# A change to a kernel

A Trainium2 kernel in Tile for eight cores. Each change is traced through the code before it is run; then its result is given, and at the end why.

## The inputs

From the reference program:

~~~python
kernel_name = 'mk_adaln_d1_jaxref_r8_333ef6'
~~~

The reference program's inputs, by name, type and shape, before any split over the cores:

~~~text
L0_attn_x: bfloat16 [16, 256, 128]
L0_attn_A_log: bfloat16 [64]
L0_attn_WB: bfloat16 [64, 128]
L0_attn_bB: bfloat16 [64]
L0_attn_WC: bfloat16 [64, 128]
L0_attn_bC: bfloat16 [64]
L0_attn_Wd: bfloat16 [1, 128]
L0_attn_bd: bfloat16 [1]
L0_attn_Wo: bfloat16 [128, 64]
L0_attn_bo: bfloat16 [128]
L0_ffn_centroids: bfloat16 [64, 128]
L0_ffn_expert_biases: bfloat16 [64]
L0_ffn_Ws_up: bfloat16 [128, 64]
L0_ffn_Ws_down: bfloat16 [64, 128]
L0_ffn_W_up: bfloat16 [64, 128, 64]
L0_ffn_W_down: bfloat16 [64, 64, 128]
L0_c: bfloat16 [16, 128]
L0_wmod: bfloat16 [128, 768]
~~~

## The kernel

This version passes the check below.

~~~python
import concourse.bass as bass
import concourse.tile as tile
from concourse import mybir
from concourse.masks import make_identity
from concourse.libnrt import PhysicalAddress, get_dma_mask_from_physical, logical_to_physical_core_id
F32 = mybir.dt.float32
BF16 = mybir.dt.bfloat16
ACT = mybir.ActivationFunctionType
ALU = mybir.AluOpType
AX = mybir.AxisListType
EPS_LN = 1e-5
EPS = 1e-6
def input_shard_spec():
    ax = ("core_a", "core_b", "hbm")
    return {"L0_attn_x": (ax, None, None), "L0_c": (ax, None)}
def kernel(tc, ins, outs):
    nc = tc.nc
    V, S, G, T = nc.vector, nc.scalar, nc.gpsimd, nc.tensor
    x = ins["L0_attn_x"]
    out = outs[0]
    ET = mybir.EngineType
    with (
        tc.tile_pool(name="w", bufs=1) as wp,
        tc.tile_pool(name="a", bufs=1) as ap,
        tc.tile_pool(name="dram", bufs=1, space=bass.MemoryType.DRAM) as dp,
        tc.tile_pool(name="pu", bufs=2, space=bass.MemoryType.PSUM) as pu,
        tc.tile_pool(name="px", bufs=1, space=bass.MemoryType.PSUM) as px,
        tc.tile_pool(name="pm", bufs=2, space=bass.MemoryType.PSUM) as pm,
        nc.allow_non_contiguous_dma("small weights"),
        tc.manual_schedule(engines={ET.PE, ET.Activation, ET.DVE, ET.Pool, ET.SP}),
    ):
        def sb(shape, dt, name):
            return wp.tile(shape, dt, name=name)
        def col(name):
            return ins[name].rearrange("(n o) -> n o", o=1)
        x_sb = sb([128, 2, 2, 128], BF16, "x_sb")
        xv = x.rearrange("b (c p j) d -> b p c (j d)", c=2, j=2)
        cT = sb([128, 2], BF16, "cT")
        wmod = sb([128, 768], BF16, "wmod")
        wstk = sb([128, 128], BF16, "wstk")
        wo = sb([128, 64], BF16, "wo")
        eb1 = sb([1, 64], BF16, "eb1")
        wsu = sb([128, 64], BF16, "wsu")
        wsd = sb([64, 128], BF16, "wsd")
        wup = sb([128, 64, 64], BF16, "wup")
        wdn = sb([128, 32, 128], BF16, "wdn")
        wdn_src = ins["L0_ffn_W_down"].rearrange("(q a) f d -> (a f) q d", a=2)
        wup_src = ins["L0_ffn_W_up"].rearrange("e d f -> d e f")
        cWd, cbd, cA, cbB, cbo = (sb([128, 1], BF16, n) for n in ("cWd", "cbd", "cA", "cbB", "cbo"))
        def twice(t):
            return t.rearrange("(b p) ... -> b p ...", b=2)
        for b in range(2):
            (nc.sync if b == 0 else nc.gpsimd).dma_start(out=x_sb[b * 64:(b + 1) * 64].rearrange("p c j d -> p c (j d)"), in_=xv[b])
        nc.scalar.dma_start(out=cT[:], in_=ins["L0_c"].rearrange("b d -> d b"))
        nc.scalar.dma_start(out=wmod[:], in_=ins["L0_wmod"][:, :])
        nc.sync.dma_start(out=wstk[0:64, :], in_=ins["L0_attn_WB"][:, :])
        nc.sync.dma_start(out=wstk[64:128, :], in_=ins["L0_ffn_centroids"][:, :])
        nc.sync.dma_start(out=cWd[:], in_=ins["L0_attn_Wd"].rearrange("o n -> n o"))
        nc.sync.dma_start(out=cbd[:], in_=ins["L0_attn_bd"].rearrange("(o n) -> o n", o=1).to_broadcast([128, 1]))
        for a in range(2):
            nc.sync.dma_start(out=cA[a * 64:(a + 1) * 64, :], in_=col("L0_attn_A_log"))
        nc.sync.dma_start(out=wo[:], in_=ins["L0_attn_Wo"][:, :])
        for a in range(2):
            nc.sync.dma_start(out=cbB[a * 64:(a + 1) * 64, :], in_=col("L0_attn_bB"))
        nc.sync.dma_start(out=cbo[:], in_=col("L0_attn_bo"))
        nc.sync.dma_start(out=eb1[:], in_=ins["L0_ffn_expert_biases"].rearrange("(o n) -> o n", o=1))
        nc.sync.dma_start(out=wsu[:], in_=ins["L0_ffn_Ws_up"][:, :])
        nc.sync.dma_start(out=wsd[:], in_=ins["L0_ffn_Ws_down"][:, :])
        for i in range(4):
            nc.sync.dma_start(out=wup[:, i * 16:(i + 1) * 16, :], in_=wup_src[:, i * 16:(i + 1) * 16, :])
        for i in range(2):
            nc.sync.dma_start(out=wdn[:, i * 16:(i + 1) * 16, :], in_=wdn_src[:, i * 16:(i + 1) * 16, :])
        S.preload_act_table_set("silu_and_others")
        idf = sb([128, 128], F32, "idf")
        make_identity(nc, idf[:])
        junk = sb([128, 512], BF16, "junk")
        V.memset(junk[:], 0.0)
        lneps = sb([128, 1], F32, "lneps")
        V.memset(lneps[:], -13.815510557964274)
        tiny = sb([128, 1], F32, "tiny")
        V.memset(tiny[:], 1e-12)
        mhalf = sb([128, 2], F32, "mhalf")
        V.memset(mhalf[:], -0.5)
        ones64 = sb([64, 64], BF16, "ones64")
        V.memset(ones64[:], 1.0)
        ones1 = sb([1, 128], BF16, "ones1")
        V.memset(ones1[:], 1.0)
        cum = ap.tile([128, 257], F32, name="cum")
        V.memset(cum[:, 0:1], 0.0)
        idb = sb([128, 128], BF16, "idb")
        V.tensor_copy(out=idb[:], in_=idf[:])
        warm_ps = px.tile([128, 512], F32, name="warm_ps", tag="y0")
        def warm(n, cols=512, t=None):
            t = warm_ps if t is None else t
            for _ in range(n):
                T.matmul(t[:, 0:cols], lhsT=junk[:, 0:128], rhs=junk[:, 0:cols], start=True, stop=True)
        warm(9)
        st1 = sb([128, 2, 2, 6], F32, "st1")
        mv1 = sb([128, 2, 2, 2], F32, "mv1")
        r1 = sb([128, 2, 2], F32, "r1")
        def stats(src, st, mv, r, c):
            for j in range(2):
                V.bn_stats(out=st[:, c, j, :], in_=src(j))
            for j in range(2):
                V.bn_aggr(out=mv[:, c, j, :], in_=st[:, c, j, :])
            V.tensor_scalar(out=r[:, c, :], in0=mv[:, c, :, 1], scalar1=EPS_LN, scalar2=None, op0=ALU.add)
            G.tensor_tensor(out=r[:, c, :], in0=r[:, c, :], in1=mhalf[:], op=ALU.pow)
        sc = sb([128, 2], F32, "sc")
        S.activation(sc[:], cT[:], ACT.Silu)
        S.preload_act_table_set("softplus")
        h1 = [[sb([128, 128], F32, f"h1{c}{j}") for j in range(2)] for c in range(2)]
        h1T = [[sb([128, 64, 2], F32, f"h1T{c}{b}") for b in range(2)] for c in range(2)]
        hl = sb([128, 4], BF16, "hl")
        mod = sb([128, 6, 2], F32, "mod")
        ca1 = sb([128, 2], F32, "ca1")
        mb = [pu.tile([128, 2, 512], F32, name=f"mb{b}", tag="up") for b in range(2)]
        h1T_ps = [[mb[b][:, 0, 0:128].rearrange("p (j t) -> p j t", j=2) for b in range(2)], None]
        wt_ps = px.tile([128, 128], BF16, name="wt_ps", tag="y1")
        mod_ps = pm.tile([128, 6, 2], F32, name="mod_ps", tag="m")
        wbT = sb([128, 64], F32, "wbT")
        cen2 = sb([128, 2, 64], F32, "cen2")
        wdr = sb([128, 64], F32, "wdr")
        def norm1(c):
            for j in range(2):
                V.tensor_scalar(out=h1[c][j][:], in0=x_sb[:, c, j, :], scalar1=mv1[:, c, j, 0:1], scalar2=r1[:, c, j:j + 1],
                                op0=ALU.subtract, op1=ALU.mult)
        def tr1(c):
            if c == 1:
                t = [pm.tile([128, 2, 64], F32, name=f"h1p{b}", tag="m") for b in range(2)]
                h1T_ps[1] = [t[0][:], t[1][:]]
            for b in range(2):
                for j in range(2):
                    T.transpose(h1T_ps[c][b][:, j], h1[c][j][b * 64:(b + 1) * 64, :], idf[b * 64:(b + 1) * 64, b * 64:(b + 1) * 64])
        def evac1(c):
            V.tensor_scalar(out=h1T[c][0][:].rearrange("p t j -> p j t"), in0=h1T_ps[c][0],
                            scalar1=ca1[:, 0:1], scalar2=mod[:, 0, 0:1], op0=ALU.mult, op1=ALU.add)
            S.activation(h1T[c][1][:].rearrange("p t j -> p j t"), h1T_ps[c][1], ACT.Identity,
                         bias=mod[:, 0, 1:2], scale=ca1[:, 1:2])
        stats(lambda j: x_sb[:, 0, j, :], st1, mv1, r1, 0)
        V.tensor_copy(out=hl[:, 0:2], in_=sc[:])
        V.tensor_sub(out=hl[:, 2:4], in0=sc[:], in1=hl[:, 0:2])
        stats(lambda j: x_sb[:, 1, j, :], st1, mv1, r1, 1)
        T.transpose(wt_ps[:], wstk[:], idb[:])
        S.copy(out=wbT[:], in_=wt_ps[:, 0:64])
        for i in (1, 0, 2, 3, 4, 5):
            for k in range(2):
                T.matmul(mod_ps[:, i, :], lhsT=wmod[:, i * 128:(i + 1) * 128], rhs=hl[:, 2 * k:2 * k + 2], start=(k == 0), stop=(k == 1))
        S.activation(ca1[:], mod_ps[:, 1, :], ACT.Identity, bias=1.0)
        S.copy(out=mod[:], in_=mod_ps[:])
        norm1(0)
        G.tensor_copy(out=wdr[:], in_=cWd[:].to_broadcast([128, 64]))
        colf = sb([128, 3], F32, "colf")
        G.tensor_copy(out=colf[:, 0:1], in_=cbd[:])
        tr1(0)
        warm(2, 256)
        evac1(0)
        Ap = sb([128, 1], F32, "Ap")
        S.activation(Ap[:], cA[:], ACT.Softplus)
        norm1(1)
        db = pu.tile([128, 2, 512], F32, name="db", tag="up")
        dl_ps, bt_ps = db[:, 0, 0:256], db[:, 1, 0:256]
        dlt = ap.tile([128, 256], F32, name="dlt")
        cs = [slice(c * 128, (c + 1) * 128) for c in range(2)]
        def proj(dst, w, c):
            for b in range(2):
                T.matmul(dst[b * 64:(b + 1) * 64, cs[c]], lhsT=w[:], rhs=h1T[c][b][:].rearrange("p t j -> p (t j)"),
                         start=True, stop=True)
        proj(dl_ps, wdr, 0)
        tr1(1)
        warm(3, 256)
        S.activation(dlt[:, cs[0]], dl_ps[:, cs[0]], ACT.Softplus, bias=colf[:, 0:1])
        evac1(1)
        proj(dl_ps, wdr, 1)
        S.activation(dlt[:, cs[1]], dl_ps[:, cs[1]], ACT.Softplus, bias=colf[:, 0:1])
        S.preload_act_table_set("exp_and_others")
        A = sb([128, 1], F32, "A")
        Ah = sb([128, 1], F32, "Ah")
        cb1 = sb([128, 2], F32, "cb1")
        G.tensor_scalar(out=cb1[:], in0=mod[:, 4, :], scalar1=1.0, scalar2=None, op0=ALU.add)
        gm = mod[:].rearrange("p (h i) b -> p h i b", h=2)[:, :, 2, :]
        gs = sb([128, 2, 2], F32, "gs")
        G.tensor_scalar(out=gs[:], in0=gm, scalar1=0.0, scalar2=2.0, op0=ALU.is_ge, op1=ALU.mult)
        G.tensor_scalar(out=gs[:], in0=gs[:], scalar1=-1.0, scalar2=None, op0=ALU.add)
        gx = sb([128, 2, 2], F32, "gx")
        G.tensor_tensor(out=gx[:], in0=gs[:], in1=gm, op=ALU.mult)
        G.tensor_scalar(out=gx[:], in0=gx[:], scalar1=0.25, scalar2=None, op0=ALU.max)
        gt = sb([128, 2, 2], F32, "gt")
        G.tensor_tensor(out=gt[:], in0=gs[:], in1=gx[:], op=ALU.mult)
        wos = sb([128, 2, 64], F32, "wos")
        for b in range(2):
            G.tensor_scalar(out=wos[:, b, :], in0=wo[:], scalar1=gt[:, 0, b:b + 1], scalar2=None, op0=ALU.mult)
        G.tensor_copy(out=colf[:, 2:3], in_=cbo[:])
        gabo = sb([128, 2], F32, "gabo")
        G.tensor_scalar(out=gabo[:], in0=gt[:, 0, :], scalar1=colf[:, 2:3], scalar2=None, op0=ALU.mult)
        G.tensor_copy(out=colf[:, 1:2], in_=cbB[:])
        bcol = sb([128, 2, 2, 64], F32, "bcol")
        G.tensor_copy(out=bcol[:, 0], in_=gabo[:].unsqueeze(2).to_broadcast([128, 2, 64]))
        G.tensor_copy(out=bcol[:, 1], in_=gt[:, 1, :].unsqueeze(2).to_broadcast([128, 2, 64]))
        woT_ps = pm.tile([128, 128], F32, name="woT_ps", tag="m")
        T.transpose(woT_ps[:], wos[:].rearrange("p b n -> p (b n)"), idf[:])
        proj(bt_ps, wbT, 1)
        proj(bt_ps, wbT, 0)
        gb_ps = pm.tile([128, 128], F32, name="gb_ps", tag="m")
        T.matmul(gb_ps[:], lhsT=bcol[:, 1].rearrange("p b t -> p (b t)"), rhs=idf[:], start=True, stop=True)
        def a_t(nm):
            return [ap.tile([128, 128], F32, name=f"{nm}{c}") for c in range(2)]
        th, E_, Ct, C2, t1, t2, rd, z, ss = (a_t(n) for n in ("th", "E_", "Ct", "C2", "t1", "t2", "rd", "z", "ss"))
        Q = [ap.tile([128, 64, 2], F32, name=f"Q{c}") for c in range(2)]
        V.tensor_tensor_scan(out=cum[:, 1:129], data0=dlt[:, cs[0]], data1=dlt[:, cs[0]],
                             initial=0.0, op0=ALU.add, op1=ALU.bypass)
        V.tensor_scalar(out=A[:], in0=Ap[:], scalar1=-1.0, scalar2=None, op0=ALU.mult)
        V.tensor_scalar(out=Ah[:], in0=Ap[:], scalar1=-0.5, scalar2=None, op0=ALU.mult)
        V.tensor_tensor_scan(out=cum[:, 129:257], data0=dlt[:, cs[1]], data1=dlt[:, cs[1]],
                             initial=cum[:, 128:129], op0=ALU.add, op1=ALU.bypass)
        iA = sb([128, 1], F32, "iA")
        V.tensor_scalar(out=iA[:], in0=A[:], scalar1=EPS, scalar2=None, op0=ALU.add)
        V.reciprocal(out=iA[:], in_=iA[:])
        woT = sb([128, 128], F32, "woT")
        V.tensor_copy(out=woT[:], in_=woT_ps[:])
        for i in range(2):
            V.tensor_copy(out=cen2[:, i, :], in_=wt_ps[:, 64:128])
        btS = ap.tile([128, 128], F32, name="btS")
        V.tensor_scalar(out=btS[:], in0=bt_ps[:, cs[1]], scalar1=colf[:, 1:2], scalar2=None, op0=ALU.add)
        x2_ps = [px.tile([128, 2, 128], F32, name=f"x2_ps{c}", tag=f"y{c}") for c in range(2)]
        S.activation(E_[0][:], dlt[:, cs[0]], ACT.Exp, scale=A[:])
        S.activation(th[0][:], dlt[:, cs[0]], ACT.Tanh, scale=Ah[:])
        S.activation(Ct[0][:], cum[:, cs[0]], ACT.Exp, scale=A[:])
        S.activation(E_[1][:], dlt[:, cs[1]], ACT.Exp, scale=A[:])
        S.activation(th[1][:], dlt[:, cs[1]], ACT.Tanh, scale=Ah[:])
        S.activation(Ct[1][:], cum[:, cs[1]], ACT.Exp, scale=A[:])
        S.preload_act_table_set("sigmoid_and_others")
        G.tensor_tensor(out=C2[0][:], in0=Ct[0][:], in1=Ct[0][:], op=ALU.mult)
        G.tensor_scalar(out=t1[1][:], in0=E_[1][:], scalar1=1.0, scalar2=None, op0=ALU.add)
        G.tensor_tensor(out=t1[1][:], in0=t1[1][:], in1=th[1][:], op=ALU.mult)
        G.tensor_scalar(out=t1[1][:], in0=t1[1][:], scalar1=1.0, scalar2=-1.0, op0=ALU.add, op1=ALU.add)
        G.tensor_tensor(out=t2[1][:], in0=t1[1][:], in1=btS[:], op=ALU.mult)
        S.activation(rd[1][:], cum[:, cs[1]], ACT.Sigmoid, scale=Ap[:], bias=lneps[:])
        S.activation(C2[1][:], Ct[1][:], ACT.Square)
        gbB = sb([128, 128], F32, "gbB")
        S.copy(out=gbB[:], in_=gb_ps[:])
        for c in range(2):
            T.matmul(x2_ps[c][:], lhsT=idb[:], rhs=x_sb[:, c], start=True, stop=False, skip_group_check=True)
            T.matmul(x2_ps[c][:], lhsT=bcol[:, 0].rearrange("p b t -> p (b t)"), rhs=idf[:].unsqueeze(1).to_broadcast([128, 2, 128]),
                     start=False, stop=False, skip_group_check=True)
        wm0 = pm.tile([128, 512], F32, name="wm0", tag="m")
        def q_mm(c):
            for j in range(2):
                for b in range(2):
                    T.matmul(x2_ps[c][b * 64:(b + 1) * 64, j, :], lhsT=Q[c][b * 64:(b + 1) * 64, :, j], rhs=woT[b * 64:(b + 1) * 64, :],
                             start=False, stop=(j == 1), skip_group_check=True)
        def w_a(c):
            V.scalar_tensor_tensor(out=t1[c][:], in0=E_[c][:], scalar=1.0, in1=th[c][:], op0=ALU.add, op1=ALU.mult)
        def w_b(c):
            V.tensor_scalar(out=t1[c][:], in0=t1[c][:], scalar1=1.0, scalar2=-1.0, op0=ALU.add, op1=ALU.add)
        def w_c(c):
            V.scalar_tensor_tensor(out=t2[c][:], in0=bt_ps[:, cs[c]], scalar=colf[:, 1:2], in1=t1[c][:], op0=ALU.add, op1=ALU.mult)
        def s_b(c):
            V.tensor_tensor_scan(out=ss[c][:], data0=z[c][:], data1=z[c][:],
                                 initial=0.0 if c == 0 else ss[0][:, 127:128], op0=ALU.add, op1=ALU.bypass)
        def s_c(c):
            V.scalar_tensor_tensor(out=Q[c][:].rearrange("p t j -> p (t j)"), in0=ss[c][:], scalar=iA[:], in1=C2[c][:],
                                   op0=ALU.mult, op1=ALU.mult)
        w_a(0)
        w_b(0)
        V.tensor_scalar(out=rd[0][:], in0=Ct[0][:], scalar1=EPS, scalar2=None, op0=ALU.add)
        w_c(0)
        V.reciprocal(out=rd[0][:], in_=rd[0][:])
        V.tensor_mul(out=z[0][:], in0=t2[0][:], in1=rd[0][:])
        s_b(0)
        s_c(0)
        warm(5, t=wm0)
        q_mm(0)
        warm(4, t=wm0)
        V.scalar_tensor_tensor(out=z[1][:], in0=rd[1][:], scalar=1.0 / EPS, in1=t2[1][:], op0=ALU.mult, op1=ALU.mult)
        s_b(1)
        s_c(1)
        q_mm(1)
        sel = sb([32, 16, 128], BF16, "sel")
        G.tensor_copy(out=sel[:].rearrange("e q (a f) -> e (q a) f", a=2), in_=idf[0:32, 0:32].unsqueeze(2).to_broadcast([32, 32, 64]))
        st2 = sb([128, 2, 2, 6], F32, "st2")
        mv2 = sb([128, 2, 2, 2], F32, "mv2")
        r2 = sb([128, 2, 2], F32, "r2")
        x2 = [sb([128, 2, 128], F32, f"x2{c}") for c in range(2)]
        h2 = [[sb([128, 128], F32, f"h2{c}{j}") for j in range(2)] for c in range(2)]
        h2T = [sb([128, 2, 2, 64], F32, f"h2T{c}") for c in range(2)]
        h2Tb = sb([128, 2, 2, 2, 64], BF16, "h2Tb")
        def ln2_a(c):
            stats(lambda j: x2_ps[c][:, j, :], st2, mv2, r2, c)
            S.copy(out=x2[c][:], in_=x2_ps[c][:])
        def ln2_b(c):
            for j in range(2):
                V.tensor_scalar(out=h2[c][j][:], in0=x2[c][:, j, :], scalar1=mv2[:, c, j, 0:1], scalar2=r2[:, c, j:j + 1],
                                op0=ALU.subtract, op1=ALU.mult)
        def ln2_c(c):
            if c == 0:
                h2T_ps = [pm.tile([128, 2, 64], F32, name=f"h2T_ps{b}", tag="m") for b in range(2)]
            else:
                hb_ = [pu.tile([128, 2, 512], F32, name=f"hb{b}", tag="up") for b in range(2)]
                h2T_ps = [hb_[b][:, 0, 0:128].rearrange("p (j t) -> p j t", j=2) for b in range(2)]
            for b in range(2):
                for j in range(2):
                    T.transpose(h2T_ps[b][:, j], h2[c][j][b * 64:(b + 1) * 64, :], idf[b * 64:(b + 1) * 64, b * 64:(b + 1) * 64])
            V.tensor_scalar(out=h2T[c][:, :, 0, :], in0=h2T_ps[0][:, :],
                            scalar1=cb1[:, 0:1], scalar2=mod[:, 3, 0:1], op0=ALU.mult, op1=ALU.add)
            S.activation(h2T[c][:, :, 1, :], h2T_ps[1][:, :], ACT.Identity, bias=mod[:, 3, 1:2], scale=cb1[:, 1:2])
            S.copy(out=h2Tb[:, c], in_=h2T[c][:])
        sg = sb([128, 2, 2, 64], F32, "sg")
        sx = sb([128, 2, 64], F32, "sx")
        rx = sb([128, 2, 64], F32, "rx")
        m8 = sb([128, 2, 2, 8], F32, "m8")
        br = sb([128, 2, 2, 64], F32, "br")
        w_ = sb([128, 2, 2, 64], BF16, "w_")
        ws = sb([128, 2, 2], F32, "ws")
        cwT = sb([64, 2, 256], BF16, "cwT")
        cwd = [dp.tile([64, 256], BF16, name=f"cwd{c}") for c in range(2)]
        cwb = sb([128, 2, 32, 256], BF16, "cwb")
        def aff(c):
            af_ps = px.tile([128, 2, 2, 64], F32, name="af_ps", tag=f"y{c}")
            for j in range(2):
                T.matmul(af_ps[:, j], lhsT=h2T[c][:, j].rearrange("p b t -> p (b t)"), rhs=cen2[:], start=(j == 0), stop=False,
                         skip_group_check=True)
            T.matmul(af_ps[:, :, 1, :], lhsT=ones1[:], rhs=eb1[:].unsqueeze(1).to_broadcast([1, 2, 64]), start=False, stop=True,
                     skip_group_check=True)
            if c == 0:
                S.activation(sg[:, c], af_ps[:, :, 0, :], ACT.Sigmoid)
                S.preload_act_table_set("silu_and_others")
            else:
                S.activation(sx[:], af_ps[:, :, 0, :], ACT.Silu, bias=tiny[:])
            return af_ps
        def sig_a(af_ps):
            V.tensor_scalar(out=rx[:], in0=af_ps[:, :, 0, :], scalar1=1e-12, scalar2=None, op0=ALU.add)
        def sig_b():
            V.reciprocal(out=rx[:], in_=rx[:])
        def sig_c():
            V.scalar_tensor_tensor(out=sg[:, 1], in0=rx[:], scalar=3.0e38, in1=sx[:], op0=ALU.min, op1=ALU.mult)
        def route_m(c, af_ps):
            for j in range(2):
                V.max(out=m8[:, c, j, :], in_=af_ps[:, j, 1, :])
            for j in range(2):
                V.match_replace(out=br[:, c, j, :], in_to_replace=m8[:, c, j, :], in_values=af_ps[:, j, 1, :], imm_value=-3.0e38)
        def route_a(c):
            V.scalar_tensor_tensor(out=w_[:, c], in0=br[:, c], scalar=-2.0e38, in1=sg[:, c], op0=ALU.is_le, op1=ALU.mult)
        def route_n(c):
            V.tensor_reduce(out=ws[:, c], in_=w_[:, c], axis=AX.X, op=ALU.add)
            V.tensor_scalar(out=ws[:, c], in0=ws[:, c], scalar1=1e-8, scalar2=None, op0=ALU.add)
            V.reciprocal(out=ws[:, c], in_=ws[:, c])
        def route_b(c):
            cwT_ps = pm.tile([64, 2, 128], BF16, name="cwT_ps", tag="m")
            for j in range(2):
                T.transpose(cwT_ps[:, j, :], w_[:, c, j, :], idb[:])
            V.tensor_copy(out=cwT[:, c], in_=cwT_ps[:].rearrange("e j t -> e (j t)"))
            nc.sync.dma_start(out=cwd[c][:], in_=cwT[:, c])
        def spread(c, qs):
            for q0, q1 in zip(qs[:-1], qs[1:]):
                for a in range(2):
                    src = cwd[c][:].rearrange("(o q a) t -> o q a t", a=2, o=1)[:, q0:q1, a, :]
                    nc.sync.dma_start(out=cwb[a * 64:(a + 1) * 64, c, q0:q1, :], in_=src.to_broadcast([64, q1 - q0, 256]))
        wm = pm.tile([128, 512], F32, name="wm", tag="m")
        ln2_a(0)
        warm(5, t=wm)
        ln2_a(1)
        ln2_b(0)
        ln2_c(0)
        ln2_b(1)
        ln2_c(1)
        wm = pm.tile([128, 512], F32, name="wm", tag="m")
        warm(2, t=wm)
        af0 = aff(0)
        route_m(0, af0)
        warm(1, t=wm)
        af1 = aff(1)
        mine = sb([128, 2, 2, 128], BF16, "mine")
        ev = [sb([128, 8, 256], BF16, f"ev{c}") for c in range(2)]
        for c in range(2):
            G.memset(ev[c][:], 0.0)
        sl = sb([128, 2, 33, 256], BF16, "sl")
        wup2 = wup[:].rearrange("p (q a) f -> p q (a f)", a=2)
        rhs = [h2Tb[:, c].rearrange("p j b t -> p (j b t)") for c in range(2)]
        y_ps = [px.tile([128, 2, 128], F32, name=f"y_ps{c}", tag=f"y{c}") for c in range(2)]
        def up(i):
            c, q0 = i // 8, (i % 8) * 4
            u = pu.tile([128, 4, 256], F32, name="u", tag="up")
            for q in range(4):
                T.matmul(u[:, q, :], lhsT=wup2[:, q0 + q, :], rhs=rhs[c], start=True, stop=True)
            S.activation(sl[:, c, q0:q0 + 4, :], u[:], ACT.Silu)
        def mul(i):
            c, q0 = i // 8, (i % 8) * 4
            V.tensor_mul(out=sl[:, c, q0:q0 + 4, :], in0=sl[:, c, q0:q0 + 4, :], in1=cwb[:, c, q0:q0 + 4, :])
        def down(i):
            c, q0 = i // 8, (i % 8) * 4
            for q in range(q0, q0 + 4):
                for j in range(2):
                    T.matmul(y_ps[c][:, j, :], lhsT=sl[:, c, q, j * 128:(j + 1) * 128], rhs=wdn[:, q, :], start=(q == 0 and j == 0),
                             stop=(q == 31 and j == 1), skip_group_check=True)
        def shared_up(c):
            ups = pm.tile([64, 256], F32, name="ups", tag="m")
            T.matmul(ups[:], lhsT=wsu[:], rhs=rhs[c], start=True, stop=True)
            S.activation(sl[0:64, c, 32, :], ups[:], ACT.Silu)
        def shared_mul(c):
            s_ps = pm.tile([64, 256], F32, name="s_ps", tag="m")
            T.matmul(s_ps[:], lhsT=ones64[:], rhs=cwT[:, c], start=True, stop=True)
            V.scalar_tensor_tensor(out=sl[0:64, c, 32, :], in0=s_ps[:], scalar=1e-8, in1=sl[0:64, c, 32, :], op0=ALU.add, op1=ALU.mult)
        def shared_down(c):
            for j in range(2):
                T.matmul(y_ps[c][:, j, :], lhsT=sl[0:64, c, 32, j * 128:(j + 1) * 128], rhs=wsd[:], start=False, stop=False,
                         skip_group_check=True)
        grB = sb([128, 2, 2, 128], F32, "grB")
        def prep(c):
            for j in range(2):
                G.tensor_scalar(out=grB[:, c, j], in0=gbB[:], scalar1=ws[:, c, j:j + 1], scalar2=None, op0=ALU.mult)
        def finish(c):
            yg = ap.tile([128, 2, 128], F32, name=f"yg{c}")
            for j in range(2):
                V.tensor_tensor(out=yg[:, j], in0=y_ps[c][:, j], in1=grB[:, c, j], op=ALU.mult)
            for j in range(2):
                V.tensor_add(out=mine[:, c, j], in0=yg[:, j], in1=x2[c][:, j])
        NB = 3
        def bc(i):
            for h in range(2):
                b_ps = pm.tile([128, 2, 256], F32, name="b_ps", tag="m")
                q0 = i * 4 + h * 2
                for q in range(2):
                    T.matmul(b_ps[:, q, :], lhsT=sel[:, q0 + q, :], rhs=cwT[0:32, 0], start=True, stop=True)
                V.tensor_mul(out=sl[:, 0, q0:q0 + 2, :], in0=sl[:, 0, q0:q0 + 2, :], in1=b_ps[:])
        route_a(0)
        up(0)
        route_b(0)
        spread(0, (4 * NB, 16, 24))
        route_m(1, af1)
        sig_a(af1)
        up(1)
        sig_b()
        sig_c()
        route_a(1)
        route_b(1)
        spread(0, (24, 32))
        spread(1, (0, 8, 16, 24, 32))
        up(2)
        bc(0)
        up(3)
        bc(1)
        up(4)
        down(0)
        bc(2)
        route_n(0)
        route_n(1)
        prep(0)
        prep(1)
        up(5)
        down(1)
        up(6)
        down(2)
        shared_up(0)
        shared_up(1)
        mul(3)
        up(7)
        mul(4)
        down(3)
        shared_mul(0)
        up(8)
        mul(5)
        down(4)
        shared_down(0)
        shared_mul(1)
        for i in range(9, 16):
            up(i)
            mul(i - 3)
            down(i - 4)
            if i == 12:
                shared_down(1)
            if i == 13:
                finish(0)
        for i in range(12, 16):
            if i > 12:
                mul(i)
            down(i)
        finish(1)
        ov = out.rearrange("(r b) (c p j) d -> b c p r (j d)", b=2, c=2, j=2)
        with tc.collective(replica_groups=[list(range(8))], shared_outs=[ev[0][:], ev[1][:]], sems=2) as cc:
            for arm in tc.SwitchCoreId([ET.Pool]):
                rank = arm.logical % 8
                src = arm.pa.phys
                dst = logical_to_physical_core_id(arm.logical - rank, arm.node_id_4, trn_type="TRN2")
                pa = PhysicalAddress.from_phys(dst, node_id=arm.node_id_4)
                legal = get_dma_mask_from_physical(src, dst)
                mask = legal
                total = sum(bin(get_dma_mask_from_physical(logical_to_physical_core_id(arm.logical - rank + r, arm.node_id_4,
                                                                                       trn_type="TRN2"), dst)).count("1")
                            for r in range(8))
                for c in range(2):
                    cc.remote_dma(ev[c][:, rank], mine[:, c].rearrange("p j d -> p (j d)"), remote_sem=cc.sems[c],
                                  pid=pa.pnc, routing_id=pa.rid, dma_engine_mask=mask)
                if rank == 0:
                    for c in range(2):
                        cc.wait_inc(cc.sems[c], total, acquire=[ev[c][:]])
        for c in range(2):
            for b, eng in ((0, nc.sync), (1, nc.scalar)):
                eng.dma_start(out=ov[b, c], in_=ev[c][b * 64:(b + 1) * 64])
~~~

## The check

Each version is built for the chip and then run in the instruction-level simulator with its race detector on. The run must end, and the outputs must be finite and agree with the reference within bounds. A version can fail by a data race, a semaphore race, a deadlock, NaN or inf, wrong values, a read of memory that it has not written, or a refusal by the build. The simulator fills memory that was never written with NaN and refuses most reads of bytes that still belong to an earlier tile. Tile gives a tile its slot at its first write; tiles of one tag take their slots in the order in which the code first writes them, while other ready work may be reordered; a deadlock over slots is found when the kernel is built.

## Change 1, to the kernel above

~~~diff
--- before.py
+++ after.py
@@ -270,7 +270,7 @@
         s_c(0)
         warm(5, t=wm0)
         q_mm(0)
-        warm(4, t=wm0)
+        warm(3, 384, t=wm0)
         V.scalar_tensor_tensor(out=z[1][:], in0=rd[1][:], scalar=1.0 / EPS, in1=t2[1][:], op0=ALU.mult, op1=ALU.mult)
         s_b(1)
         s_c(1)
@@ -291,19 +291,24 @@
             for j in range(2):
                 V.tensor_scalar(out=h2[c][j][:], in0=x2[c][:, j, :], scalar1=mv2[:, c, j, 0:1], scalar2=r2[:, c, j:j + 1],
                                 op0=ALU.subtract, op1=ALU.mult)
-        def ln2_c(c):
+        h2T_ps = [None, None]
+        def ln2_t(c):
             if c == 0:
-                h2T_ps = [pm.tile([128, 2, 64], F32, name=f"h2T_ps{b}", tag="m") for b in range(2)]
+                hb_ = [pu.tile([128, 2, 512], F32, name=f"hb{b}", tag="up") for b in range(2)]
+                t = [hb_[b][:, 0, 0:128].rearrange("p (j t) -> p j t", j=2) for b in range(2)]
             else:
-                hb_ = [pu.tile([128, 2, 512], F32, name=f"hb{b}", tag="up") for b in range(2)]
-                h2T_ps = [hb_[b][:, 0, 0:128].rearrange("p (j t) -> p j t", j=2) for b in range(2)]
+                h_ = pm.tile([128, 2, 2, 64], F32, name="h2T_ps", tag="m")
+                t = [h_[:, b] for b in range(2)]
+            h2T_ps[c] = t
             for b in range(2):
                 for j in range(2):
-                    T.transpose(h2T_ps[b][:, j], h2[c][j][b * 64:(b + 1) * 64, :], idf[b * 64:(b + 1) * 64, b * 64:(b + 1) * 64])
-            V.tensor_scalar(out=h2T[c][:, :, 0, :], in0=h2T_ps[0][:, :],
-                            scalar1=cb1[:, 0:1], scalar2=mod[:, 3, 0:1], op0=ALU.mult, op1=ALU.add)
-            S.activation(h2T[c][:, :, 1, :], h2T_ps[1][:, :], ACT.Identity, bias=mod[:, 3, 1:2], scale=cb1[:, 1:2])
-            S.copy(out=h2Tb[:, c], in_=h2T[c][:])
+                    T.transpose(t[b][:, j], h2[c][j][b * 64:(b + 1) * 64, :], idf[b * 64:(b + 1) * 64, b * 64:(b + 1) * 64])
+        def ln2_e(c, b):
+            if (c, b) == (0, 1):
+                S.activation(h2T[c][:, :, b, :], h2T_ps[c][b], ACT.Identity, bias=mod[:, 3, b:b + 1], scale=cb1[:, b:b + 1])
+            else:
+                V.tensor_scalar(out=h2T[c][:, :, b, :], in0=h2T_ps[c][b],
+                                scalar1=cb1[:, b:b + 1], scalar2=mod[:, 3, b:b + 1], op0=ALU.mult, op1=ALU.add)
         sg = sb([128, 2, 2, 64], F32, "sg")
         sx = sb([128, 2, 64], F32, "sx")
         rx = sb([128, 2, 64], F32, "rx")
@@ -357,22 +362,20 @@
                     nc.sync.dma_start(out=cwb[a * 64:(a + 1) * 64, c, q0:q1, :], in_=src.to_broadcast([64, q1 - q0, 256]))
         wm = pm.tile([128, 512], F32, name="wm", tag="m")
         ln2_a(0)
-        warm(5, t=wm)
+        warm(3, t=wm)
         ln2_a(1)
         ln2_b(0)
-        ln2_c(0)
+        ln2_t(0)
+        ln2_e(0, 0)
+        ln2_e(0, 1)
+        S.copy(out=h2Tb[:, 0], in_=h2T[0][:])
+        warm(1, t=wm)
+        af0 = aff(0)
         ln2_b(1)
-        ln2_c(1)
-        wm = pm.tile([128, 512], F32, name="wm", tag="m")
-        warm(2, t=wm)
-        af0 = aff(0)
+        ln2_t(1)
         route_m(0, af0)
-        warm(1, t=wm)
-        af1 = aff(1)
         mine = sb([128, 2, 2, 128], BF16, "mine")
         ev = [sb([128, 8, 256], BF16, f"ev{c}") for c in range(2)]
-        for c in range(2):
-            G.memset(ev[c][:], 0.0)
         sl = sb([128, 2, 33, 256], BF16, "sl")
         wup2 = wup[:].rearrange("p (q a) f -> p q (a f)", a=2)
         rhs = [h2Tb[:, c].rearrange("p j b t -> p (j b t)") for c in range(2)]
@@ -423,22 +426,27 @@
                     T.matmul(b_ps[:, q, :], lhsT=sel[:, q0 + q, :], rhs=cwT[0:32, 0], start=True, stop=True)
                 V.tensor_mul(out=sl[:, 0, q0:q0 + 2, :], in0=sl[:, 0, q0:q0 + 2, :], in1=b_ps[:])
         route_a(0)
+        ln2_e(1, 0)
         up(0)
         route_b(0)
-        spread(0, (4 * NB, 16, 24))
+        ln2_e(1, 1)
+        G.tensor_copy(out=h2Tb[:, 1], in_=h2T[1][:])
+        for c in range(2):
+            G.memset(ev[c][:], 0.0)
+        spread(0, (4 * NB, 16, 24, 32))
+        up(1)
+        bc(0)
+        up(2)
+        af1 = aff(1)
+        sig_a(af1)
+        bc(1)
+        up(3)
+        sig_b()
         route_m(1, af1)
-        sig_a(af1)
-        up(1)
-        sig_b()
         sig_c()
         route_a(1)
         route_b(1)
-        spread(0, (24, 32))
         spread(1, (0, 8, 16, 24, 32))
-        up(2)
-        bc(0)
-        up(3)
-        bc(1)
         up(4)
         down(0)
         bc(2)
~~~

### Trace

1. Hunks in order.
   - `warm(4, t=wm0)` becomes `warm(3, 384, t=wm0)`: `wm0`, tag "m".
   - `ln2_c` splits into `ln2_t` (transposes) and `ln2_e` (evacuations). For c=0 the targets move from "m" to two "up" tiles `hb0`, `hb1`. For c=1 they move to one "m" tile `h_` of [128, 2, 2, 64].
   - Calls are reordered. The second `wm` is gone, `af1` moves later, the copy into `h2Tb[:, 1]` moves to GpSimd, and the `ev` memsets move down.
   - In the routing part `ln2_e(1, ·)`, `spread`, `bc`, `up`, `aff(1)` and `route_m(1)` are interleaved anew.

2. Warm matmuls. `wm0` is [128, 512] F32, one 2 KiB bank. 384 columns lie inside it, and `junk` is 512 wide and memset. Each matmul has start and stop, and nobody reads the result. Closed.

3. PSUM capacity. "up" has 2 slots of 4 KiB, 4 banks. y0 and y1 take one bank each. "m" has 2 slots of one bank. `h_` holds 2·2·64·4 = 1024 bytes and fits one bank. The total stays at 8 banks.

4. Tag "up": can the order jam? First writes run `mb0`, `mb1`, `db`, `hb0`, `hb1`, then `u` for `up(0)`. The last read of `db` is `w_c(0)`, which precedes `q_mm(0)`, so `hb0` and `hb1` find both slots free. They are released by `ln2_e(0, 0)` on VectorE and `ln2_e(0, 1)` on ScalarE, both ahead of `up(0)`. `up(2)` needs the slot of `up(0)`, freed by its Silu. No cycle.

5. Tag "m". First writes run `wm0`, `wm`, `h_`, `cwT_ps` of `route_b(0)`, two `b_ps` of `bc(0)`, two of `bc(1)`, `cwT_ps` of `route_b(1)`. `h_` takes the slot of `wm0`. The last `warm(1, t=wm)` comes before `ln2_t(1)`, so `cwT_ps` can take the slot of `wm`. `h_` stays live until `ln2_e(1, 1)`, which VectorE runs right after the `cwT` copy and before the `bc(0)` products. The `b_ps` matmuls therefore wait on VectorE work that does not wait on them. Closed.

6. Tags y0 and y1. `y_ps` is now made by `px.tile` before `aff(1)` runs. Could `y_ps[1]` take the bank first? Slots go at first write: `af1` is written after `up(2)`, and `y_ps[1]` first by `down(8)` at i = 12. `af1` is read by the Silu into `sx`, `sig_a` and `route_m(1)`, all earlier. Closed.

7. Data sources. `up(0)` reads `h2Tb[:, 0]`, written by the `S.copy` after `ln2_e(0, 1)`. `aff(1)` reads `h2T[1]`, written by `ln2_e(1, 0)` and `ln2_e(1, 1)`, both before it. `up(8)` reads `h2Tb[:, 1]`, written by the GpSimd copy, SBUF to SBUF, which is legal there. `spread(0, (12, 16, 24, 32))` covers q 12 to 31, while `bc(0..2)` covers 0 to 11: still all 32. `bc(1)` reads `sl` 4..7 from `up(1)`, already issued. The `ev` memsets still precede the collective in the code.

8. Activation functions. `ln2_e(0, 1)` uses Identity before the sigmoid, and the silu set is loaded inside `aff(0)` before `up(0)`. The Silu into `sx` follows that load. Nothing here changes set.

9. `ln2_t(1)` itself. `h_ = pm.tile([128, 2, 2, 64], F32, ...)` and `t = [h_[:, b] for b in range(2)]` place both b halves in one bank, at bytes 0–511 and 512–1023 of each partition. The transposes read `h2[c][j][b * 64:(b + 1) * 64, :]`:
   - b=0, j=0: input partitions 0–63, output columns 0–63, output partitions 0–127.
   - b=0, j=1: input partitions 0–63, columns 64–127.
   - b=1, j=0: input partitions 64–127, columns 128–191.
   - b=1, j=1: input partitions 64–127, columns 192–255.

   The contraction is 64 rows, starting at 0 for b=0 and at 64 for b=1. The Trainium skill's TensorE page takes the row tile position from the operands' start partition, and says that matmuls in distinct row groups run concurrently, starting about 4 ns apart. So the second and third transposes sit on disjoint row tiles, may be in flight together, and write the same bank in all four quadrants.

10. Does anything order them? The columns are disjoint, so there is no data dependence through bytes. Both are on the TensorE queue, and the framework leaves two TensorE instructions to queue order, which is not enough across row tiles. The Trainium skill's PSUM page says that different row tiles may not access one bank at the same time, that software must synchronise them, and that two such writes into one bank × quadrant raise the collision error. No full-array matmul stands between b=0, j=1 and b=1, j=0: the loop emits them back to back. All of `h2[1]` comes from `ln2_b(1)` on VectorE, whose second write gates b=0, j=1, so b=1, j=0 has its input as soon as that transpose starts.

11. Is the same pattern elsewhere harmless? `tr1` and the old `ln2_c` give each b its own tile: `mb0`/`mb1`, `h1p0`/`h1p1`, `h2T_ps0`/`h2T_ps1`. The new c=0 branch does so too, with `hb0`/`hb1` in separate slots. `q_mm` uses row halves b in one bank, but writes output partitions `b * 64:(b + 1) * 64`, so the quadrants differ. In `aff`, the K=1 matmul shares array rows with the K=128 ones. Only `h_` joins two disjoint row tiles on the same bank and quadrants.

12. Weighing. Slot orders, sources and tables hold. The fault met first is the pair of unordered TensorE writes from row tiles 0 and 64 into the bank of `h_`, back to back on any schedule since TensorE keeps program order. The forecast is a PSUM bank conflict reported as a race.

Verdict before the run: it fails with a data race (chance of passing: 10 in 100).

### Result

The version failed with a data race.

~~~text
concourse.bass_interp.WorkerRaceCondition: Worker process crashed during simulation: 1 (exit code 1), 2 (exit code 1), 3 (exit code 1), 4 (exit code 1), 5 (exit code 1), 6 (exit code 1), 7 (exit code 1), 8 (exit code 1)
Worker 1 raised bass_rust.PsumBankConflict: PSUM bank conflict (core 0): PE WRITE(h2T_ps_450) and the earlier PE WRITE(h2T_ps_450) both use PSUM bank 7, partitions 0-31, and nothing orders them: the earlier instruction is PE instruction #120 and engine PE is only synchronized with PE instructions through #112. PSUM collision: two Tensor Engine matmuls from different row tiles (stationary operands at SBUF partitions 0 and 64, tiling mode 64x128) write the same PSUM bank quadrant (partitions 0-127 and 0-127) without ordering. The PE array runs different row tiles of one tiling mode concurrently; [cut]
Prior Instruction I-452 :  PE Matmult wait:S[DVE_88]>=62 out=[dt.float32@h2T_ps_450_set+64:[[256, 128], [1, 64]]] in=[dt.float32@idf_152_set:[[128, 64], [1, 64]], dt.float32@h211_397_set:[[128, 64], [1, 128]]] start_tensor_calc=True stop_tensor_calc=True is_transpose=True tile_size=(64, 128) tile_position=(0, 0)  layer=timed_kernel
Current Instruction I-453 :  PE Matmult out=[dt.float32@h2T_ps_450_set+128:[[256, 128], [1, 64]]] in=[dt.float32@idf_152_set+8256:[[128, 64], [1, 64]], dt.float32@h210_396_set+8192:[[128, 64], [1, 128]]] start_tensor_calc=True stop_tensor_calc=True is_transpose=True tile_size=(64, 128) tile_position=(64, 0)  layer=timed_kernel
Prior Instruction Traceback:
File "kernel.py", line 375, in kernel
ln2_t(1)
File "kernel.py", line 305, in ln2_t
T.transpose(t[b][:, j], h2[c][j][b * 64:(b + 1) * 64, :], idf[b * 64:(b + 1) * 64, b * 64:(b + 1) * 64])
~~~

## Trying a fix

Steps 9 and 10 found this fault: the message's I-452 (row tile 0) and I-453 (row tile 64) are their b=0, j=1 and b=1, j=0 transposes, both in bank 7. Each b needs its own "m" tile; no other printed place repeats the slip.

~~~diff
--- before.py
+++ after.py
@@ -298,6 +298,5 @@
                 t = [hb_[b][:, 0, 0:128].rearrange("p (j t) -> p j t", j=2) for b in range(2)]
             else:
-                h_ = pm.tile([128, 2, 2, 64], F32, name="h2T_ps", tag="m")
-                t = [h_[:, b] for b in range(2)]
+                t = [pm.tile([128, 2, 64], F32, name=f"h2T_ps{b}", tag="m")[:] for b in range(2)]
             h2T_ps[c] = t
             for b in range(2):
~~~

Two live tiles never share a bank, so row tiles 0 and 64 no longer meet. The new risk is tag "m", whose 2 slots are both taken. `wm0` and `wm` are finished before `ln2_t(1)`. `cwT_ps` waits for `ln2_e(1, 0)`, which VectorE runs before the `cwT` copy; the next slot waits for that copy or `ln2_e(1, 1)`. No cycle follows. A fault hidden later in the reordered routing remains possible but looks unlikely. Chance of passing: 87 in 100.

The patched version passed the check.

The run confirms that one "m" tile per b removes the bank conflict and that both slots suffice without a deadlock; the patched version was not run on a chip. It is a cure, with no ordering added between the transposes. It gives up the change's single tile `h_` for c=1, so `cwT_ps` of `route_b(0)` can no longer take the slot of `wm` and waits for `ln2_e(1, 0)`. The code shows no other place to mend.

## Why change 1 failed

The rule comes from the message and the Trainium skill's PSUM page: different row tiles of one tiling mode must not write one bank quadrant unordered, and queue order does not supply that ordering. Before the change, `ln2_c` gave each b its own tile.

The chip is harmed too: the PSUM page measures such writes as error 1004 from 4 fp32 columns per matmul; these have 64. This kernel on a chip: not run.

The trace in hindsight. Steps 9 and 10 decided it.

Step 5 is false at "First writes run `wm0`, `wm`, `h_`, `cwT_ps` of `route_b(0)`, two `b_ps` of `bc(0)`, two of `bc(1)`, `cwT_ps` of `route_b(1)`": before `wm0` tag "m" also has `mod_ps`, `h1p0`, `h1p1`, `woT_ps` and `gb_ps`. From `wm0` to `route_b(1)` the order is right for the failing version; after that the tag also has the two `b_ps` of `bc(2)`, two `ups` and two `s_ps`.

The first result settles that the build completed, so no slot cycle over "m" or "up" was found. The patched version keeps the reordered calls, which clears the doubts of steps 4, 6 and 7 in the simulator. Its tag "m" has one tile more than the failing version's, and that order also built and ran.

To carry over. When a change merges per-half PSUM tiles into one, list for each matmul or transpose the partitions its inputs start at and the bank and quadrants it writes; two different row tiles of one tiling mode must not write one bank quadrant without an ordering, which the TensorE queue does not give; outputs in different banks or quadrants avoid the conflict.
